# Per-group expert counting and block-table building moved into the drain of the batch pipeline, with the first shared-expert batches re-placed around it

A Trainium2 kernel in raw Bass, reviewed for correctness before it was run.

## The reference

~~~python
import numpy as np
import jax
import jax.numpy as jnp
def _softmax(x, axis=-1):
    return jax.nn.softmax(x, axis=axis)
def _gelu(x):
    return jax.nn.gelu(x, approximate=True)
def _silu(x):
    return jax.nn.silu(x)
def _sigmoid(x):
    return jax.nn.sigmoid(x)
def _layernorm(x, axis=-1, eps=1e-05):
    m = jnp.mean(x, axis=axis, keepdims=True)
    v = jnp.var(x, axis=axis, keepdims=True)
    return (x - m) / jnp.sqrt(v + eps)
def _scatter_add(tgt, idx, src, axis=0):
    return tgt.at[idx].add(src)
def _segment_sum(src, seg, n):
    return jax.ops.segment_sum(src, seg, n)
kernel_name = 'mk_adj_ffn_d1_adj_r2_e3c1ee'
def setup_inputs(seed: int=0):
    np.random.seed(seed)
    _w = jnp.asarray
    def _rec_inputs():
        import jax
        import jax.numpy as jnp
        _gk = jax.random.key(seed)
        x = -0.0002928 + 1 * jax.random.normal(jax.random.fold_in(_gk, 1), (16, 512, 128), jnp.float32)
        _w = (1.0 + jnp.arange(512, dtype=jnp.float32)) ** (-0.5)
        _w = _w / _w.mean()
        _pij = jnp.clip(0.00390625 * _w[:, None] * _w[None, :], 0.0, 1.0)
        _a = jax.random.uniform(jax.random.fold_in(_gk, 2), (16, 512, 512)) < _pij
        _af = _a.astype(jnp.float32)
        _af = _af * jax.random.uniform(jax.random.fold_in(_gk, 3), (16, 512, 512), jnp.float32, 0.05, 0.999995)
        adj = _af
        return (x, adj)
    x, adj = _rec_inputs()
    def _L0_gnn_setup():
        import jax, jax.numpy as jnp
        import numpy as np
        B, N, D = (4, 2048, 128)
        DENSITY = 0.02
        key = jax.random.key(seed)
        kx, ka1, ka2, kwt, kbt, kwh, kth = jax.random.split(key, 7)
        x = jax.random.normal(kx, (B, N, D), dtype=jnp.float32)
        mask = jax.random.uniform(ka1, (B, N, N)) < DENSITY
        vals = jax.random.uniform(ka2, (B, N, N), dtype=jnp.float32)
        adj = jnp.where(mask, vals, 0.0).astype(jnp.float32)
        s = 0.02
        W_t = s * jax.random.normal(kwt, (D, D), dtype=jnp.float32)
        b_t = s * jax.random.normal(kbt, (D,), dtype=jnp.float32)
        W_h = s * jax.random.normal(kwh, (D, D), dtype=jnp.float32)
        theta = s * jax.random.normal(kth, (D, D), dtype=jnp.float32)
        return {'x': x, 'adj': adj, 'W_t': W_t, 'b_t': b_t, 'W_h': W_h, 'theta': theta}
    _L0_gnn_all = _L0_gnn_setup()
    _L0_gnn_in = {k: v for k, v in _L0_gnn_all.items() if k in ('W_t', 'b_t', 'W_h', 'theta')}
    del _L0_gnn_all
    def _L0_ffn_setup():
        import jax, jax.numpy as jnp
        import numpy as np
        B, S, D, F, E, K = (8, 1024, 128, 512, 8, 2)
        key = jax.random.key(seed)
        ks = jax.random.split(key, 10)
        s = 0.02
        return {'x': jax.random.normal(ks[0], (B, S, D), dtype=jnp.float32), 'Wr': jax.random.normal(ks[1], (D, E), dtype=jnp.float32) * s, 'W1s': jax.random.normal(ks[2], (D, F), dtype=jnp.float32) * s, 'b1s': jnp.zeros((F,), dtype=jnp.float32), 'W2s': jax.random.normal(ks[3], (F, D), dtype=jnp.float32) * s, 'b2s': jnp.zeros((D,), dtype=jnp.float32), 'W1p': jax.random.normal(ks[4], (E, D, F), dtype=jnp.float32) * s, 'b1p': jnp.zeros((E, F), dtype=jnp.float32), 'W2p': jax.random.normal(ks[5], (E, F, D), dtype=jnp.float32) * s, 'b2p': jnp.zeros((E, D), dtype=jnp.float32)}
    _L0_ffn_all = _L0_ffn_setup()
    _L0_ffn_in = {k: v for k, v in _L0_ffn_all.items() if k in ('Wr', 'W1s', 'b1s', 'W2s', 'b2s', 'W1p', 'b1p', 'W2p', 'b2p')}
    del _L0_ffn_all
    return {'x': x, 'adj': adj, 'L0_gnn_W_t': _L0_gnn_in['W_t'], 'L0_gnn_b_t': _L0_gnn_in['b_t'], 'L0_gnn_W_h': _L0_gnn_in['W_h'], 'L0_gnn_theta': _L0_gnn_in['theta'], 'L0_ffn_Wr': _L0_ffn_in['Wr'], 'L0_ffn_W1s': _L0_ffn_in['W1s'], 'L0_ffn_b1s': _L0_ffn_in['b1s'], 'L0_ffn_W2s': _L0_ffn_in['W2s'], 'L0_ffn_b2s': _L0_ffn_in['b2s'], 'L0_ffn_W1p': _L0_ffn_in['W1p'], 'L0_ffn_b1p': _L0_ffn_in['b1p'], 'L0_ffn_W2p': _L0_ffn_in['W2p'], 'L0_ffn_b2p': _L0_ffn_in['b2p']}
def reference(x, adj, L0_gnn_W_t, L0_gnn_b_t, L0_gnn_W_h, L0_gnn_theta, L0_ffn_Wr, L0_ffn_W1s, L0_ffn_b1s, L0_ffn_W2s, L0_ffn_b2s, L0_ffn_W1p, L0_ffn_b1p, L0_ffn_W2p, L0_ffn_b2p):
    import jax
    import jax.numpy as jnp
    def _L0_gnn_ref(x, adj, W_t, b_t, W_h, theta):
        import jax, jax.numpy as jnp
        import numpy as np
        B, N, D = (4, 2048, 128)
        DENSITY = 0.02
        in_degrees = jnp.sum(adj, axis=-1)
        norm = jnp.power(in_degrees + 1e-06, -0.5)[..., None]
        f_hom = jnp.einsum('bnd,de->bne', x, theta) * norm
        f_hom = jnp.einsum('bnm,bmd->bnd', adj, f_hom) * norm
        f_het = jnp.einsum('bnd,de->bne', x, W_h)
        gate = jax.nn.sigmoid(jnp.einsum('bnd,de->bne', x, W_t) + b_t)
        out = gate * f_hom + (1.0 - gate) * f_het
        return jax.nn.elu(out)
    def _L0_ffn_ref(x, Wr, W1s, b1s, W2s, b2s, W1p, b1p, W2p, b2p):
        import jax, jax.numpy as jnp
        import numpy as np
        B, S, D, F, E, K = (8, 1024, 128, 512, 8, 2)
        gelu = lambda t: jax.nn.gelu(t, approximate=False)
        shared = gelu(x @ W1s + b1s) @ W2s + b2s
        rw = jax.nn.softmax(x @ Wr, axis=-1)
        topw, topi = jax.lax.top_k(rw, K)
        topw = topw / jnp.sum(topw, axis=-1, keepdims=True)
        mask = jnp.sum(jax.nn.one_hot(topi, E, dtype=topw.dtype) * topw[..., None], axis=-2)
        h = gelu(jnp.einsum('bsd,edf->bsef', x, W1p) + b1p)
        priv = jnp.einsum('bsef,efd->bsed', h, W2p) + b2p
        routed = jnp.einsum('bsed,bse->bsd', priv, mask)
        return shared + routed
    x = x + _L0_gnn_ref(_layernorm(x, axis=-1), adj, L0_gnn_W_t, L0_gnn_b_t, L0_gnn_W_h, L0_gnn_theta)
    x = x + _L0_ffn_ref(_layernorm(x, axis=-1), L0_ffn_Wr, L0_ffn_W1s, L0_ffn_b1s, L0_ffn_W2s, L0_ffn_b2s, L0_ffn_W1p, L0_ffn_b1p, L0_ffn_W2p, L0_ffn_b2p)
    return x
_drawn_inputs = setup_inputs
def setup_inputs(seed=0):
    import zlib
    import numpy as np
    out = dict(_drawn_inputs(seed))
    spreads = {'L0_ffn_b1s': (0.0, 0.8),
     'L0_ffn_b2s': (0.0, 0.8),
     'L0_ffn_b1p': (0.0, 0.8),
     'L0_ffn_b2p': (0.0, 2.0)}
    factors = {'L0_gnn_b_t': 5.716,
     'L0_gnn_W_h': 8.0,
     'L0_ffn_Wr': 8.0,
     'L0_ffn_W1s': 8.0,
     'L0_ffn_W2s': 8.0,
     'L0_ffn_W1p': 8.0,
     'L0_ffn_W2p': 8.0}
    for name, (base, spread) in spreads.items():
        noise = np.random.default_rng([zlib.crc32(name.encode()), seed]).standard_normal(out[name].shape)
        drawn = base * np.exp(spread * noise) if base else spread * noise
        out[name] = jnp.asarray(drawn.astype(out[name].dtype))
    for name, factor in factors.items():
        out[name] = (out[name] * factor).astype(out[name].dtype)
    return out
~~~

## The kernel before

This version passed the check below.

Parts that the change does not touch are left out, as marked.

~~~python
from contextlib import ExitStack
import concourse.bass as bass
from concourse import mybir
ALU = mybir.AluOpType
ACT = mybir.ActivationFunctionType
AX = mybir.AxisListType
F32 = mybir.dt.float32
F16 = mybir.dt.float16
I32 = mybir.dt.int32
P = 128
WS = 64.0
BLK = 256
GROUP_BATCHES = (10, 6)
GROUPS = len(GROUP_BATCHES)
RING = 11
AHEAD = 6
EARLY = 4
ADDS_IN_C = 4
BIG = 1.0e30
LN_EPS, DEG_EPS = 1e-5, 1e-6
HET = 5
MIX_HOM, MIX_OUT, MIX_ELU, MIX_X2, MIX_STATS, MIX = 4, 5, 6, 7, 8, 9
R_MASK, R_GAP, R_RANK_READ, R_IDX, ROUTE = 12, 13, 16, 19, 22
def build(nc, x, adj, W_t, b_t, W_h, theta, Wr, W1s, b1s, W2s, b2s, W1p, b1p, W2p, b2p, out):
    NB, S, D = x.shape
    T = S // P
    F = W1s.shape[1]
    FC = F // P
    E = Wr.shape[1]
    assert D == P and S == 512 and F == 512 and E == 8 and NB == sum(GROUP_BATCHES) and NB % 2 == EARLY % 2 == 0
    FIRST = [sum(GROUP_BATCHES[:g]) for g in range(GROUPS + 1)]
    REG = NB * S + BLK
    NBLKS = [(2 * n * S - E) // BLK + E for n in GROUP_BATCHES]
    NBLKS[-1] += sum(NBLKS) % 2
    BLK0 = [sum(NBLKS[:g]) for g in range(GROUPS + 1)]
    NK, MOST = sum(NBLKS), max(NBLKS)
    BG = max(GROUP_BATCHES)
    PADROW = E * REG
    MAXB = BG * S // BLK
    rows = nc.dram_tensor("expert_rows", (PADROW + BLK, 2 * D), F16, kind="Internal").ap()
    ys = [nc.dram_tensor(f"expert_out{g}", (NBLKS[g] * BLK, D), F32, kind="Internal").ap() for g in range(GROUPS)]
    xc_dram = nc.dram_tensor("xn2_t", (NB * P, 2 * S), F16, kind="Internal").ap()
    with ExitStack() as ctx:
        def sb(name, shape, dt=F32):
            return ctx.enter_context(nc.sbuf_tensor(name, shape, dt))
        def sem(name):
            return ctx.enter_context(nc.semaphore(name))
        def sem2(name):
            return [sem(name + "_even"), sem(name + "_odd")]
        ps = ctx.enter_context(nc.psum_tensor("ps", [P, 8, 512], F32))
# ... lines 51 to 152 left out
        proj_done, th_done, het_done, hom_done, mix, elu_min, elu_exp = (
            sem("proj_done"), sem("th_done"), sem("het_done"), sem("hom_done"), sem("mix"), sem("elu_min"), sem("elu_exp"))
        eps2, rsq2, xn2_done, high_done, low_done = sem("eps2"), sem("rsq2"), sem("xn2_done"), sem("high_done"), sem("low_done")
        xc_turned, xc_out, logits_done, gap_exp, rank_done, route, rows_go = (
            sem("xc_turned"), sem("xc_out"), sem("logits_done"), sem("gap_exp"), sem("rank_done"), sem("route"), sem("rows_go"))
        counted, count_done, pad_rows, tables, indices = sem("counted"), sem("count_done"), sem("pad_rows"), sem("tables"), sem("indices")
        rows_in, y_saved, rows_turned, xb_out = sem2("rows_in"), sem2("y_saved"), sem("rows_turned"), sem("xb_out")
        up_done, h_done, split_hi, split_done, down_done, y_part, y_done = (
            sem("up_done"), sem("h_done"), sem("split_hi"), sem("split_done"), sem("down_done"), sem("y_part"), sem("y_done"))
        xcb_in, out_saved, gathered = sem2("xcb_in"), sem("out_saved"), [sem(f"gathered{r}") for r in range(RING)]
        sh_up, sh_h, sh_split, sh_down, sh_comb, sh_add, wb_done = (
            sem("sh_up"), sem("sh_h"), sem("sh_split"), sem("sh_down"), sem("sh_comb"), sem("sh_add"), sem("wb_done"))
        TABLES = 11
        def back(half, par, n):
            q = (par - n) % 2
            h = half + (par - n - q) // 2
            return 2 * h + q, h, q
        def known(b):
            return isinstance(b, int)
        def parts(b):
            return [not (known(b) and not 0 <= b - n < NB) for n in range(5)]
        def steps(eng, body):
            for half in (0, 1):
                body(half)
            with eng.Fori(2, NB // 2 - 1) as half:
# ... lines 178 to 190 left out
        CUTS = {2: (0, 1), 3: (2, 3), NB - 1: (4,), NB: (5, 6), NB + 1: (7, 8)}
        def cut_in(step):
            return CUTS.get(step, ()) if known(step) else ()
        def cut_order(n):
# ... lines 195 to 197 left out
        def _(sp):
# ... lines 199 to 219 left out
            def keep_save(b, turn, p):
                sp.wait_ge(route, ROUTE * (b + 1))
                sp.dma_start(keep[:, bass.ds(b, 1), :], kp[:, p]).then_inc(keep_saved[p], 16)
            def body(half):
                for par in range(2):
                    b = back(half, par, 0)[0]
# ... lines 226 to 258 left out
            for src, dst in ((W_t, w_gnn[:, 0:D]), (W_h, w_gnn[:, D:2 * D]), (theta, w_gnn[:, 2 * D:3 * D]), (Wr, wr_f[:])):
                sp.dma_start(dst, src).then_inc(const_in, 16)
            sp.dma_start(bt_row[:], b_t.rearrange("(a d) -> a d", a=1)).then_inc(const_in, 16)
            steps(sp, body)
            sp.wait_ge(pad_rows, 1)
            for e in range(E):
                row = sp.value_load(tab_pad[0:1, e:e + 1], min_val=0, max_val=PADROW - BLK)
                sp.dma_start(rows[bass.ds(row, BLK), :].rearrange("(s p) c -> p s c", p=P), zeros16[:]).then_inc(pad_zeroed, 16)
            sp.wait_ge(tables, TABLES * GROUPS + 2)
            sp.wait_ge(pad_zeroed, 16 * E)
            sp.wait_ge(empty_zeroed, 16)
# ... lines 270 to 307 left out
        def _(pool):
            pool.memset(zeros16[:], 0.0).then_inc(const_made, 1)
            pool.memset(b1_rows[:], 0.0).then_inc(const_made, 1)
            pool.wait_ge(const_made, 2)
            pool.dma_start(b1_rows[0:E * FC, :], b1p.rearrange("e (c p) -> (e c) p", p=P)).then_inc(bias_in, 16)
            pool.dma_start(b1_rows[E * FC:(E + 1) * FC, :], b1s.rearrange("(c p) -> c p", p=P)).then_inc(bias_in, 16)
            pool.dma_start(b2[:], b2p.rearrange("(a e) d -> a e d", a=1).to_broadcast([P, E, D])).then_inc(bias_in, 16)
            pool.dma_start(b2s_bc[:], b2s.rearrange("(a d) -> a d", a=1).to_broadcast([P, D])).then_inc(bias_in, 16)
            pool.dma_start(rows[PADROW:PADROW + BLK, :].rearrange("(s p) c -> p s c", p=P), zeros16[:]).then_inc(empty_zeroed, 16)
            pool.memset(ident[:], 0.0).then_inc(const_made, 1)
            pool.memset(before[:], 1.0).then_inc(const_made, 1)
            pool.memset(ones16[:], 1.0).then_inc(const_made, 1)
            pool.memset(mhalf[:], -0.5).then_inc(const_made, 1)
            pool.memset(eps[:, :, 0:1], LN_EPS).then_inc(const_made, 1)
            pool.memset(eps[:, :, 1:2], DEG_EPS).then_inc(const_made, 1)
            pool.iota(iota_e[:], [[0, T], [1, E]], base=0, channel_multiplier=0, allow_small_or_imprecise_dtypes=True).then_inc(const_made, 1)
            pool.wait_ge(const_made, 9)
            pool.affine_select(out=ident[:], in_=ident[:], compare_op=ALU.not_equal, fill=1.0, base=0,
# ... lines 326 to 329 left out
            pool.tensor_copy(ident16[:], ident[:]).then_inc(const_made, 1)
            pool.iota(blk_iota[:], [[1, MOST]], base=0, channel_multiplier=0, allow_small_or_imprecise_dtypes=True).then_inc(const_made, 1)
            pool.iota(cap_iota[:], [[BLK, MAXB]], base=0, channel_multiplier=0, allow_small_or_imprecise_dtypes=True).then_inc(const_made, 1)
            pool.iota(reg_base[:], [[REG, E]], base=0, channel_multiplier=0, allow_small_or_imprecise_dtypes=True).then_inc(const_made, 1)
            pool.memset(prefix[:], 0.0).then_inc(const_made, 1)
            pool.memset(lower[:], 0.0).then_inc(const_made, 1)
# ... lines 336 to 353 left out
            def scatter(half, par):
                b, turn, p = back(half, par, 4)
                pool.wait_ge(low_done, b + 1)
                pool.wait_ge(high_done, b + 1)
                pool.wait_ge(route, ROUTE * b + R_IDX)
                pool.sem_inc(rows_go, 1)
                for j in range(2 * T):
# ... lines 361 to 385 left out
        def _(act):
# ... lines 387 to 525 left out
            for q in range(2):
                gelu(NK - 2 + q, q, False)
            act.wait_ge(split_done, NK)
            with act.Fori(EARLY // 2, NB // 2) as half:
                for q in range(2):
                    shared_gelu(2 * half + q, q, False)
        @block.vector
        def _(dve):
# ... lines 534 to 542 left out
            def normalise2_tile(half, par, t):
# ... lines 544 to 549 left out
                if t == T - 1:
                    last.then_inc(xn2_done, 1)
            def low(half, par):
                b, turn, p = back(half, par, 3)
                dve.wait_ge(high_done, b + 1)
                dve.tensor_tensor(xr[:, p, :, 1, :], xn2[:], xr[:, p, :, 0, :], ALU.subtract).then_inc(low_done, 1)
            def first_stats(half, par):
                b, turn, p = back(half, par, 0)
                dve.wait_ge(x_in[p], 16 * (turn + 1))
                for t in range(T):
                    last = dve.bn_stats(stats[:, t], xin[:, p, t])
                last.then_inc(stats1, 1)
            def first_stats_ready(half, par):
                b = back(half, par, 0)[0]
                dve.wait_ge(stats1, 2 * b + 1)
                if not (known(b) and b < 2):
                    dve.wait_ge(eps1, b - 1)
            def first_variances(half, par):
                b, turn, p = back(half, par, 0)
                for t in range(T):
                    last = dve.bn_aggr(mvd[:, p, t, 0:2], stats[:, t])
                last.then_inc(stats1, 1)
            def het_tile(half, par, t):
                b, turn, p = back(half, par, 1)
                dve.wait_ge(th_done, T * b + t + 1)
                dve.scalar_tensor_tensor(out=het[:, t], in0=th[:, t], scalar=1.0, in1=ps[:, 3 + t % 2, D:2 * D],
                                         op0=ALU.subtract, op1=ALU.mult).then_inc(het_done, 1)
            def gate_of(half, par):
                dve.tensor_scalar(gate[:], th[:], 0.5, 0.5, ALU.mult, ALU.add).then_inc(het_done, 1)
            def combine(half, par):
                b, turn, p = back(half, par, 2)
                m = MIX * b
                dve.wait_ge(het_done, HET * (b + 1))
                dve.wait_ge(hom_done, b + 1)
                for t in range(T):
                    dve.scalar_tensor_tensor(out=mix_o[:, t], in0=ps[:, 5, t * D:(t + 1) * D], scalar=rs1[:, p, t, 1:2],
                                             in1=gate[:, t], op0=ALU.mult, op1=ALU.mult).then_inc(mix, 1)
                dve.wait_ge(mix, m + MIX_HOM)
                dve.scalar_tensor_tensor(out=mix_o[:], in0=het[:], scalar=-0.5, in1=mix_o[:], op0=ALU.mult, op1=ALU.add).then_inc(mix, 1)
            def elu_max(half, par):
                b = back(half, par, 2)[0]
# ... lines 591 to 610 left out
            def second_variances(half, par):
# ... lines 612 to 614 left out
                last.then_inc(mix, 1)
            def choose(half, par, s1, s2, s3):
                b, turn, p = back(half, par, 3)
                r = ROUTE * b
                lg = ps[:, 7, 0:T * E].rearrange("p (t e) -> p t e", e=E)
                hot = [kp[:, p, k * T * E:(k + 1) * T * E].rearrange("p (t e) -> p t e", e=E) for k in range(2)]
                def less(logit, top, n):
                    dve.wait_ge(route, r + n)
                    dve.tensor_tensor(r_ne[:], logit, r_top[:, top].unsqueeze(2).to_broadcast([P, T, E]), ALU.is_lt).then_inc(route, 1)
                def candidates(n):
                    dve.wait_ge(route, r + n)
                    dve.scalar_tensor_tensor(out=r_cand[:], in0=r_ne[:], scalar=64.0, in1=iota_e[:], op0=ALU.mult, op1=ALU.add).then_inc(route, 1)
                def least(n):
                    dve.wait_ge(route, r + n)
                    dve.tensor_reduce(r_idx[:], r_cand[:], AX.X, ALU.min).then_inc(route, 1)
                def one_hot(k, n):
                    dve.wait_ge(route, r + n)
                    dve.tensor_tensor(hot[k], iota_e[:], r_idx[:].unsqueeze(2).to_broadcast([P, T, E]), ALU.is_equal).then_inc(route, 1)
                if s3:
                    dve.wait_ge(logits_done, b + 1)
                    if not (known(b) and b < 2):
                        dve.wait_ge(keep_saved[p], 16 * turn)
                    dve.tensor_reduce(r_top[:, 0], lg, AX.X, ALU.max).then_inc(route, 1)
                    less(lg, 0, 1)
                    candidates(2)
# ... lines 640 to 645 left out
                if s3:
                    dve.wait_ge(route, r + 5)
                    dve.scalar_tensor_tensor(out=r_l2[:], in0=hot[0], scalar=-BIG, in1=lg, op0=ALU.mult, op1=ALU.add).then_inc(route, 1)
                if s2:
                    residual(half, par)
                if s1:
                    het_tile(half, par, 1)
                if s3:
                    dve.wait_ge(route, r + 6)
                    dve.tensor_reduce(r_top[:, 1], r_l2[:], AX.X, ALU.max).then_inc(route, 1)
                if s2:
                    second_stats(half, par, (0, 1))
# ... lines 658 to 675 left out
                if s3:
                    dve.wait_ge(route, r + 11)
                    dve.tensor_tensor(r_mask[:, p], hot[0], hot[1], ALU.add).then_inc(route, 1)
                    dve.tensor_tensor(r_gap[:], r_top[:, 1], r_top[:, 0], ALU.subtract).then_inc(route, 1)
                    dve.wait_ge(route, r + 12)
                    dve.tensor_reduce(r_red[:], r_mask[:, p].rearrange("p t e -> p e t"), AX.X, ALU.add).then_inc(route, 1)
                if s1:
                    gate_of(half, par)
# ... lines 684 to 686 left out
            def place(half, par, s1, s3, s4):
# ... lines 688 to 694 left out
                if s4:
                    dve.wait_ge(rank_done, b + 1)
                    dve.tensor_tensor(r_pos[:], ps[:, 7, 64:64 + T * E].rearrange("p (t e) -> p t e", e=E),
                                      reg_base[:].unsqueeze(1).to_broadcast([P, T, E]), ALU.add).then_inc(route, 1)
                if s1:
                    normalise_tile(half, par, 2)
                if s4:
                    dve.wait_ge(route, r + 16)
                    dve.tensor_tensor(r_prod[:].rearrange("p (k t) e -> p k (t e)", k=2), hot2,
                                      r_pos[:].rearrange("p t e -> p (t e)").unsqueeze(1).to_broadcast([P, 2, T * E]), ALU.mult).then_inc(route, 1)
                if s1:
                    normalise_tile(half, par, 3)
                if s4:
                    dve.wait_ge(route, r + 17)
                    dve.tensor_reduce(pos, r_prod[:], AX.X, ALU.add).then_inc(route, 1)
                    if not (known(b) and b < 2):
                        dve.wait_ge(scattered[p], 16 * 2 * T * turn)
                    dve.wait_ge(route, r + R_IDX - 1)
                    dve.tensor_copy(idx[:, p], pos).then_inc(route, 1)
                    dve.wait_ge(gap_exp, b + 1)
                    dve.tensor_scalar(r_sum[:], r_exp[:], 1.0, WS, ALU.add, ALU.mult).then_inc(route, 1)
                    dve.wait_ge(route, r + 20)
                    dve.reciprocal(w[:, 0:T], r_sum[:]).then_inc(route, 1)
                if s3:
                    normalise2_tile(half, par, 0)
                    normalise2_tile(half, par, 1)
                if s4:
                    dve.wait_ge(route, r + 21)
                    dve.tensor_tensor(w[:, T:2 * T], w[:, 0:T], r_exp[:], ALU.mult).then_inc(route, 1)
                if s3:
                    normalise2_tile(half, par, 2)
                    normalise2_tile(half, par, 3)
            def shared_split(b):
                q = b % 2
                dve.wait_ge(sh_h, FC * (b + 1))
                if b >= 2:
                    dve.wait_ge(sh_down, b - 1)
                dve.tensor_tensor(h_lo[:, q], h_sb[:, q], h_hi[:, q], ALU.subtract).then_inc(sh_split, 1)
            def shared_out(b):
                dve.wait_ge(sh_down, b + 1)
                dve.wait_ge(x2_saved[b % 2], 16 * (b // 2 + 1))
                dve.scalar_tensor_tensor(out=x2_all[:, b], in0=ps[:, 4 + b % 2], scalar=1.0 / WS, in1=x2_all[:, b],
                                         op0=ALU.mult, op1=ALU.add).then_inc(sh_comb, 1)
            def cut_low(n):
                e, q = cut_order(n), n % 2
                dve.wait_ge(w_high, n + 1)
                dve.scalar_tensor_tensor(out=w1[:, e, 1, :], in0=w_stage[:, q, 0, :], scalar=WS, in1=w1[:, e, 0, :],
                                         op0=ALU.mult, op1=ALU.subtract)
                dve.scalar_tensor_tensor(out=w2[:, e, :, 1], in0=w_stage[:, q, 1, :].rearrange("p (c d) -> p c d", c=FC), scalar=WS,
                                         in1=w2[:, e, :, 0], op0=ALU.mult, op1=ALU.subtract).then_inc(w_low, 1)
            def body(half):
                for par in range(2):
                    b = back(half, par, 0)[0]
                    s0, s1, s2, s3, s4 = parts(b)
                    place(half, par, s1, s3, s4)
                    if s0:
                        first_stats(half, par)
                        first_stats_ready(half, par)
                    if s3:
                        low(half, par)
                    if s0:
                        first_variances(half, par)
                    if s2:
                        combine(half, par)
                    choose(half, par, s1, s2, s3)
                    for n in cut_in(b):
                        cut_low(n)
                    if known(b) and b == NB + 3:
                        shared_split(0)
                    if known(b) and b == 0:
                        cut_router_weights()
            def cut_router_weights():
                dve.wait_ge(const_in, 16 * 5)
                dve.wait_ge(bias_in, 16 * 4)
                dve.tensor_scalar(wr16[:, 0], wr_f[:], WS, None, ALU.mult).then_inc(setup_v, 1)
                dve.tensor_tensor(b2[:], b2[:], b2s_bc[:].unsqueeze(1).to_broadcast([P, E, D]), ALU.add).then_inc(setup_v, 1)
                dve.wait_ge(setup_v, 1)
                dve.scalar_tensor_tensor(out=wr16[:, 1], in0=wr_f[:], scalar=WS, in1=wr16[:, 0], op0=ALU.mult, op1=ALU.subtract).then_inc(setup_v, 1)
                dve.wait_ge(setup_v, 3)
                dve.tensor_scalar(b2[:], b2[:], WS, None, ALU.mult).then_inc(setup_v, 1)
            dve.wait_ge(const_in, 16 * 5)
            dve.tensor_copy(bt16[:, 0], bt_row[:]).then_inc(bt_cut, 1)
            dve.wait_ge(bt_cut, 1)
            dve.tensor_tensor(bt16[:, 1], bt_row[:], bt16[:, 0], ALU.subtract).then_inc(bt_cut, 1)
            steps(dve, body)
            def make_tables(g):
                m = TABLES * g
                own, n = [BLK0[g], BLK0[g + 1]], NBLKS[g]
                t_past, t_eraw, t_used, t_off, t_row, numbers = (t[:, 0:n] for t in (t_past_all, t_eraw_all, t_used_all, t_off_all, t_row_all, blk_iota))
                dve.tensor_tensor(t_cmp[:], cap_iota[:].unsqueeze(1).to_broadcast([P, E, MAXB]),
                                  t_cnt[:, g].unsqueeze(2).to_broadcast([P, E, MAXB]), ALU.is_lt).then_inc(tables, 1)
                dve.wait_ge(tables, m + 1)
                dve.tensor_reduce(t_nblk[:], t_cmp[:], AX.X, ALU.add).then_inc(tables, 1)
                dve.wait_ge(tables, m + 2)
                dve.tensor_tensor(t_low[:], lower[:], t_nblk[:].unsqueeze(1).to_broadcast([P, E, E]), ALU.mult).then_inc(tables, 1)
                dve.wait_ge(tables, m + 3)
                dve.tensor_reduce(t_start[:], t_low[:], AX.X, ALU.add).then_inc(tables, 1)
                dve.wait_ge(tables, m + 4)
                dve.tensor_tensor(t_end[:], t_start[:], t_nblk[:], ALU.add)
                dve.scalar_tensor_tensor(out=t_delta[:, g], in0=t_start[:], scalar=float(BLK), in1=t_first[:, g], op0=ALU.mult, op1=ALU.subtract).then_inc(tables, 1)
                dve.wait_ge(tables, m + 5)
                dve.tensor_tensor(t_past, t_end[:].unsqueeze(1).to_broadcast([P, n, E]),
                                  numbers.unsqueeze(2).to_broadcast([P, n, E]), ALU.is_le).then_inc(tables, 1)
                dve.wait_ge(tables, m + 6)
                dve.tensor_reduce(t_eraw, t_past, AX.X, ALU.add).then_inc(tables, 1)
                dve.wait_ge(tables, m + 7)
                dve.tensor_scalar(t_used, t_eraw, float(E), None, ALU.is_lt)
                dve.tensor_scalar(t_ef[:, own[0]:own[1]], t_eraw, float(E - 1), None, ALU.min)
                dve.tensor_tensor(t_past, t_eraw.unsqueeze(2).to_broadcast([P, n, E]),
                                  iota_e[:, 0, :].unsqueeze(1).to_broadcast([P, n, E]), ALU.is_equal)
                dve.tensor_scalar(t_row, numbers, float(BLK), float(-PADROW), ALU.mult, ALU.add).then_inc(tables, 1)
                dve.wait_ge(tables, m + 8)
                dve.tensor_tensor(t_past, t_past, t_delta[:, g].unsqueeze(1).to_broadcast([P, n, E]), ALU.mult)
                dve.tensor_tensor(t_row, t_row, t_used, ALU.mult).then_inc(tables, 1)
                dve.wait_ge(tables, m + 9)
                dve.tensor_reduce(t_off, t_past, AX.X, ALU.add).then_inc(tables, 1)
                dve.wait_ge(tables, m + 10)
                dve.scalar_tensor_tensor(out=tab_row[:, own[0]:own[1]], in0=t_row, scalar=float(PADROW), in1=t_off,
                                         op0=ALU.add, op1=ALU.subtract).then_inc(tables, 1)
            def make_indices(g):
                n = GROUP_BATCHES[g]
                y_prod, y_off = y_prod_all[:, 0:n * 2 * T], y_off_all[:, 0:n * 2 * T]
                dve.tensor_tensor(y_prod.rearrange("p (b k) e -> p b k e", b=n),
                                  keep[:, FIRST[g]:FIRST[g + 1], 0:2 * T * E].rearrange("p b (k e) -> p b k e", e=E),
                                  t_delta[:, g].unsqueeze(1).unsqueeze(1).to_broadcast([P, n, 2 * T, E]), ALU.mult).then_inc(indices, 1)
                dve.wait_ge(indices, 3 * g + 1)
                dve.tensor_reduce(y_off, y_prod, AX.X, ALU.add).then_inc(indices, 1)
                dve.wait_ge(indices, 3 * g + 2)
                dve.tensor_tensor(y_idx[:, g, 0:n * 2 * T].rearrange("p (b k) -> p b k", b=n), y_off.rearrange("p (b k) -> p b k", b=n),
                                  keep[:, FIRST[g]:FIRST[g + 1], 64:72], ALU.add).then_inc(indices, 1)
            def add_up(b):
                q, r = b % 2, b % RING
                dve.tensor_copy(wb[:, q], keep[:, b, 72:80]).then_inc(wb_done, 1)
                dve.wait_ge(gathered[r], 16 * 2 * T * (b // RING + 1))
                dve.wait_ge(wb_done, b + 1)
                for k in range(2):
                    if k == 1:
                        dve.wait_ge(sh_add, 2 * T * b + T)
                    for t in range(T):
                        a = x2_all[:, b, t * D:(t + 1) * D]
                        dve.scalar_tensor_tensor(out=a, in0=yg[:, r, k * T + t], scalar=wb[:, q, k * T + t:k * T + t + 1], in1=a,
                                                 op0=ALU.mult, op1=ALU.add).then_inc(sh_add, 1)
            for q in range(2):
                dve.wait_ge(keep_saved[q], 16 * NB // 2)
            for g in range(GROUPS):
                last = dve.tensor_reduce(t_sum[:, g], keep[:, FIRST[g]:FIRST[g + 1], 0:2 * T * E].rearrange("p b (k e) -> p e b k", e=E), AX.XY, ALU.add)
            last.then_inc(counted, 1)
            dve.tensor_copy(t_first[:, 0], reg_base[:]).then_inc(counted, 1)
            dve.memset(t_ef[:, NK:NK + 4], 0.0)
            dve.wait_ge(counted, 2)
            dve.tensor_copy(t_own[:], t_sum[:]).then_inc(counted, 1)
            dve.wait_ge(count_done, 1)
            dve.tensor_copy(t_cnt[:].rearrange("p g e -> p (g e)"), ps[:, 7, 128:128 + GROUPS * E]).then_inc(counted, 1)
            for g in range(GROUPS):
                dve.wait_ge(counted, 4 + g)
                dve.tensor_tensor(t_first[:, g + 1], t_first[:, g], t_cnt[:, g], ALU.add).then_inc(counted, 1)
            dve.wait_ge(counted, 4 + GROUPS)
            dve.tensor_copy(tab_pad[:], t_first[:, GROUPS]).then_inc(pad_rows, 1)
            for g in range(GROUPS):
                make_tables(g)
                shared_split(1 + g)
                shared_out(g)
            dve.tensor_copy(tab_e[:], t_ef[:, 0:NK])
            dve.scalar_tensor_tensor(out=t_pair[:], in0=t_ef[:, 1:NK + 3], scalar=float(E), in1=t_ef[:, 0:NK + 2], op0=ALU.mult, op1=ALU.add).then_inc(tables, 1)
            dve.wait_ge(tables, TABLES * GROUPS + 1)
            dve.scalar_tensor_tensor(out=tab_four[:], in0=t_pair[:, 2:NK + 2], scalar=float(E * E), in1=t_pair[:, 0:NK],
                                     op0=ALU.mult, op1=ALU.add).then_inc(tables, 1)
            for q in range(2):
                dve.wait_ge(x2_saved[q], 16 * NB // 2)
            for b in range(1 + GROUPS, EARLY):
                shared_split(b)
                shared_out(b - 1)
            shared_out(EARLY - 1)
            for g in range(GROUPS):
                make_indices(g)
            dve.wait_ge(sh_down, EARLY)
            def split(k, q, first):
# ... lines 872 to 875 left out
                dve.wait_ge(split_hi, k + 1)
                dve.tensor_tensor(h_lo[:, q, :, 0:BLK], h_sb[:, q, :, 0:BLK], h_hi[:, q, :, 0:BLK], ALU.subtract).then_inc(split_done, 1)
            def y_to_sbuf(k, turn, q, first):
                e = dve.value_load(tab_e[0:1, bass.ds(k, 1)], min_val=0, max_val=E - 1)
# ... lines 880 to 882 left out
                o = ps[:, 4 + q].rearrange("p (s h d) -> p s h d", s=2, h=2)
                dve.tensor_tensor(y_half[:, q], o[:, :, 1], b2[:, bass.ds(e, 1), :].to_broadcast([P, 2, D]), ALU.add).then_inc(y_part, 1)
                dve.wait_ge(y_part, k + 1)
                dve.tensor_tensor(y_sb[:, q], o[:, :, 0], y_half[:, q], ALU.add).then_inc(y_done, 1)
# ... lines 887 to 905 left out
            y_to_sbuf(NK - 1, NK // 2 - 1, 1, False)
            dve.wait_ge(down_done, NK)
            shared_split(EARLY)
            for i in range(NB - EARLY):
# ... lines 910 to 920 left out
        def _(pe):
# ... lines 922 to 949 left out
            def project(half, par, tiles):
                b, turn, p = back(half, par, 1)
                pe.wait_ge(xn_out, b + 1)
                for t in tiles:
# ... lines 954 to 958 left out
                    pe.matmul(ps[:, 3 + t % 2, 0:D], ones16[0:1, :], bt16[:, 0], start=False, stop=False)
                    pe.matmul(ps[:, 3 + t % 2, 0:D], ones16[0:1, :], bt16[:, 1], start=False, stop=True).then_inc(proj_done, 1)
            def logits(half, par):
                b, turn, p = back(half, par, 3)
                pe.wait_ge(xc_out, b + 1)
                if known(b) and b == 0:
                    pe.wait_ge(setup_v, 3)
                else:
                    pe.wait_ge(route, ROUTE * (b - 1) + R_RANK_READ)
                for t in range(T):
                    o = ps[:, 7, t * E:(t + 1) * E]
# ... lines 970 to 973 left out
                last.then_inc(logits_done, 1)
            def homophily(half, par):
                b, turn, p = back(half, par, 2)
                pe.wait_ge(adj_out, T * (b + 1))
                pe.wait_ge(th_done, T * (b + 1))
                if not (known(b) and b == 0):
                    pe.wait_ge(mix, MIX * (b - 1) + MIX_HOM)
                for t in range(T):
                    for j in range(T):
                        last = pe.matmul(ps[:, 5, t * D:(t + 1) * D], adj_t[:, j, t * P:(t + 1) * P], f_sb[:, j],
                                         start=(j == 0), stop=(j == T - 1))
                last.then_inc(hom_done, 1)
            def rank(half, par):
                b, turn, p = back(half, par, 3)
                pe.wait_ge(route, ROUTE * b + R_MASK)
                def o(t):
                    return ps[:, 7, 64 + t * E:64 + T * E]
                pe.matmul(o(0), before[:], r_mask[:, p].rearrange("p t e -> p (t e)"), start=True, stop=False)
                for t in range(T - 1):
                    for u in range(t + 1, T):
                        pe.matmul(ps[:, 7, 64 + u * E:64 + (u + 1) * E], ones16[:], r_mask[:, p, t], start=False, stop=False)
                for u in range(T):
                    last = pe.matmul(ps[:, 7, 64 + u * E:64 + (u + 1) * E], ones16[:], prefix[:, p], start=False, stop=(u == T - 1))
                last.then_inc(rank_done, 1)
            def body(half):
                for par in range(2):
                    b = back(half, par, 0)[0]
                    s0, s1, s2, s3, s4 = parts(b)
                    if s2:
                        homophily(half, par)
                    if s1:
                        turn_xn(half, par)
                    if s3:
                        turn_xc(half, par)
                    if s1:
                        turn_adj(half, par, 1, 2)
                        turn_adj(half, par, 1, 3)
                    if s3:
                        logits(half, par)
                    if s1:
                        project(half, par, (0, 1))
                    if s0:
                        turn_adj(half, par, 0, 0)
                    if s1:
                        project(half, par, (2, 3))
                    if s0:
                        turn_adj(half, par, 0, 1)
                    if s3:
                        rank(half, par)
                    if known(b) and b == 0:
                        pe.wait_ge(bias_in, 16 * 4)
                        pe.transpose(ps[:, 6, 0:P], b1_rows[:], ident[:]).then_inc(b1_turned, 1)
                    if known(b) and b == NB + 1:
# ... lines 1027 to 1030 left out
            def shared_up(b, q, turn, first):
                pe.wait_ge(xcb_in[q], 16 * (turn + 1))
                for c in range(FC):
# ... lines 1034 to 1037 left out
                    pe.matmul(ps[:, c], hi, xcb[:, q, 1], start=False, stop=False)
                    pe.matmul(ps[:, c], lo, xcb[:, q, 0], start=False, stop=True).then_inc(sh_up, 1)
            def shared_down(b, q, first):
                pe.wait_ge(sh_split, b + 1)
                if not first:
                    pe.wait_ge(sh_comb, b - 1)
                for t in range(T):
                    o = ps[:, 4 + q, t * D:(t + 1) * D]
                    for c in range(FC):
                        hh, hl = h_hi[:, q, c, t * P:(t + 1) * P], h_lo[:, q, c, t * P:(t + 1) * P]
                        pe.matmul(o, hh, w2[:, E, c, 0], start=(c == 0), stop=False)
                        pe.matmul(o, hh, w2[:, E, c, 1], start=False, stop=False)
                        last = pe.matmul(o, hl, w2[:, E, c, 0], start=False, stop=(c == FC - 1))
                last.then_inc(sh_down, 1)
            pe.wait_ge(const_made, 12)
            pe.wait_ge(const_in, 16 * 5)
            pe.wait_ge(bt_cut, 2)
            steps(pe, body)
            pe.wait_ge(counted, 3)
            last = pe.matmul(ps[:, 7, 128:128 + GROUPS * E], ones16[:], t_own[:].rearrange("p g e -> p (g e)"), start=True, stop=True)
            last.then_inc(count_done, 1)
            for b in range(EARLY):
                shared_down(b, b % 2, b < 2)
                if b + 2 < EARLY:
                    shared_up(b + 2, b % 2, b // 2 + 1, False)
            pe.wait_ge(tables, TABLES * GROUPS + 2)
            pe.wait_ge(w_low, E + 1)
            pe.wait_ge(sh_h, FC * EARLY)
            pe.wait_ge(sh_comb, EARLY)
            def expert(k):
                return pe.value_load(tab_e[0:1, bass.ds(k, 1)], min_val=0, max_val=E - 1)
            def turn_rows(k, turn, q, first):
                pe.wait_ge(rows_in[q], 16 * (turn + 1))
                if not first:
                    pe.wait_ge(xb_out, k - 1)
                for h in range(2):
# ... lines 1074 to 1119 left out
            for k in range(NK - 4, NK):
                if k + 2 < NK:
                    up(expert(k + 2), k + 2, k % 2, False)
                down(expert(k), k, k % 2, False)
            pe.wait_ge(h_done, 2 * NK)
            pe.wait_ge(y_done, NK)
            shared_up(EARLY, 0, EARLY // 2, True)
            with pe.Fori(EARLY // 2, NB // 2 - 1) as half:
# ... lines 1128 to 1134 left out
_INS = ['x', 'adj', 'L0_gnn_W_t', 'L0_gnn_b_t', 'L0_gnn_W_h', 'L0_gnn_theta', 'L0_ffn_Wr', 'L0_ffn_W1s', 'L0_ffn_b1s',
        'L0_ffn_W2s', 'L0_ffn_b2s', 'L0_ffn_W1p', 'L0_ffn_b1p', 'L0_ffn_W2p', 'L0_ffn_b2p']
_OUTS = [((16, 512, 128), 'float32')]
def kernel(**inputs):
# ... lines 1139 to 1144 left out
    for name in _INS:
        a = _np.ascontiguousarray(inputs[name])
        arrays[f"in_{name}_dram"] = a
        args.append(nc.dram_tensor(f"in_{name}_dram", a.shape, _mybir.dt.from_np(a.dtype), kind="ExternalInput").ap())
    for i, (shape, dtype) in enumerate(_OUTS):
        dt = _mybir.dt.from_np(_np.dtype(dtype))
        args.append(nc.dram_tensor(f"out_{i}_dram", shape, dt, kind="ExternalOutput").ap())
# ... lines 1152 to 1156 left out
~~~

## The change

The change stops counting both groups' expert tokens together after the last pipeline step. Group 0 (batches 0 to 9) is counted at step NB, its cross-partition sum runs on the tensor engine at step NB+1, and its block tables are built in the same step, while later batches are still being routed. Only group 1's count and tables then remain after the steps. The shared-expert split and combine calls are re-spaced on the vector engine so that `shared_down` and the last count overlap.

~~~diff
--- before.py
+++ after.py
@@ -161,8 +161,9 @@
             sem("up_done"), sem("h_done"), sem("split_hi"), sem("split_done"), sem("down_done"), sem("y_part"), sem("y_done"))
         xcb_in, out_saved, gathered = sem2("xcb_in"), sem("out_saved"), [sem(f"gathered{r}") for r in range(RING)]
         sh_up, sh_h, sh_split, sh_down, sh_comb, sh_add, wb_done = (
             sem("sh_up"), sem("sh_h"), sem("sh_split"), sem("sh_down"), sem("sh_comb"), sem("sh_add"), sem("wb_done"))
+        COUNTS = 4
         TABLES = 11
         def back(half, par, n):
             q = (par - n) % 2
             h = half + (par - n - q) // 2
@@ -710,8 +711,10 @@
                     if not (known(b) and b < 2):
                         dve.wait_ge(scattered[p], 16 * 2 * T * turn)
                     dve.wait_ge(route, r + R_IDX - 1)
                     dve.tensor_copy(idx[:, p], pos).then_inc(route, 1)
+                    if known(b) and b == NB - 1:
+                        shared_split(0)
                     dve.wait_ge(gap_exp, b + 1)
                     dve.tensor_scalar(r_sum[:], r_exp[:], 1.0, WS, ALU.add, ALU.mult).then_inc(route, 1)
                     dve.wait_ge(route, r + 20)
                     dve.reciprocal(w[:, 0:T], r_sum[:]).then_inc(route, 1)
@@ -741,43 +744,22 @@
                 dve.scalar_tensor_tensor(out=w1[:, e, 1, :], in0=w_stage[:, q, 0, :], scalar=WS, in1=w1[:, e, 0, :],
                                          op0=ALU.mult, op1=ALU.subtract)
                 dve.scalar_tensor_tensor(out=w2[:, e, :, 1], in0=w_stage[:, q, 1, :].rearrange("p (c d) -> p c d", c=FC), scalar=WS,
                                          in1=w2[:, e, :, 0], op0=ALU.mult, op1=ALU.subtract).then_inc(w_low, 1)
-            def body(half):
-                for par in range(2):
-                    b = back(half, par, 0)[0]
-                    s0, s1, s2, s3, s4 = parts(b)
-                    place(half, par, s1, s3, s4)
-                    if s0:
-                        first_stats(half, par)
-                        first_stats_ready(half, par)
-                    if s3:
-                        low(half, par)
-                    if s0:
-                        first_variances(half, par)
-                    if s2:
-                        combine(half, par)
-                    choose(half, par, s1, s2, s3)
-                    for n in cut_in(b):
-                        cut_low(n)
-                    if known(b) and b == NB + 3:
-                        shared_split(0)
-                    if known(b) and b == 0:
-                        cut_router_weights()
-            def cut_router_weights():
-                dve.wait_ge(const_in, 16 * 5)
-                dve.wait_ge(bias_in, 16 * 4)
-                dve.tensor_scalar(wr16[:, 0], wr_f[:], WS, None, ALU.mult).then_inc(setup_v, 1)
-                dve.tensor_tensor(b2[:], b2[:], b2s_bc[:].unsqueeze(1).to_broadcast([P, E, D]), ALU.add).then_inc(setup_v, 1)
-                dve.wait_ge(setup_v, 1)
-                dve.scalar_tensor_tensor(out=wr16[:, 1], in0=wr_f[:], scalar=WS, in1=wr16[:, 0], op0=ALU.mult, op1=ALU.subtract).then_inc(setup_v, 1)
-                dve.wait_ge(setup_v, 3)
-                dve.tensor_scalar(b2[:], b2[:], WS, None, ALU.mult).then_inc(setup_v, 1)
-            dve.wait_ge(const_in, 16 * 5)
-            dve.tensor_copy(bt16[:, 0], bt_row[:]).then_inc(bt_cut, 1)
-            dve.wait_ge(bt_cut, 1)
-            dve.tensor_tensor(bt16[:, 1], bt_row[:], bt16[:, 0], ALU.subtract).then_inc(bt_cut, 1)
-            steps(dve, body)
+            def count_own(g):
+                for q in range(2):
+                    dve.wait_ge(keep_saved[q], 16 * ((FIRST[g + 1] + 1 - q) // 2))
+                dve.tensor_reduce(t_sum[:, g], keep[:, FIRST[g]:FIRST[g + 1], 0:2 * T * E].rearrange("p b (k e) -> p e b k", e=E), AX.XY, ALU.add).then_inc(counted, 1)
+                if g == 0:
+                    dve.tensor_copy(t_first[:, 0], reg_base[:])
+                    dve.memset(t_ef[:, NK:NK + 4], 0.0)
+                dve.wait_ge(counted, COUNTS * g + 1)
+                dve.tensor_copy(t_own[:, g], t_sum[:, g]).then_inc(counted, 1)
+            def count_out(g):
+                dve.wait_ge(count_done, g + 1)
+                dve.tensor_copy(t_cnt[:, g], ps[:, 7, 128:128 + E]).then_inc(counted, 1)
+                dve.wait_ge(counted, COUNTS * g + 3)
+                dve.tensor_tensor(t_first[:, g + 1], t_first[:, g], t_cnt[:, g], ALU.add).then_inc(counted, 1)
             def make_tables(g):
                 m = TABLES * g
                 own, n = [BLK0[g], BLK0[g + 1]], NBLKS[g]
                 t_past, t_eraw, t_used, t_off, t_row, numbers = (t[:, 0:n] for t in (t_past_all, t_eraw_all, t_used_all, t_off_all, t_row_all, blk_iota))
@@ -810,8 +792,48 @@
                 dve.tensor_reduce(t_off, t_past, AX.X, ALU.add).then_inc(tables, 1)
                 dve.wait_ge(tables, m + 10)
                 dve.scalar_tensor_tensor(out=tab_row[:, own[0]:own[1]], in0=t_row, scalar=float(PADROW), in1=t_off,
                                          op0=ALU.add, op1=ALU.subtract).then_inc(tables, 1)
+            def body(half):
+                for par in range(2):
+                    b = back(half, par, 0)[0]
+                    s0, s1, s2, s3, s4 = parts(b)
+                    place(half, par, s1, s3, s4)
+                    if s0:
+                        first_stats(half, par)
+                        first_stats_ready(half, par)
+                    if s3:
+                        low(half, par)
+                    if s0:
+                        first_variances(half, par)
+                    if s2:
+                        combine(half, par)
+                    if known(b) and b == NB + 1:
+                        count_out(0)
+                    choose(half, par, s1, s2, s3)
+                    for n in cut_in(b):
+                        cut_low(n)
+                    if known(b) and b == NB:
+                        count_own(0)
+                    if known(b) and b == NB + 1:
+                        dve.wait_ge(counted, COUNTS)
+                        make_tables(0)
+                    if known(b) and b == 0:
+                        cut_router_weights()
+            def cut_router_weights():
+                dve.wait_ge(const_in, 16 * 5)
+                dve.wait_ge(bias_in, 16 * 4)
+                dve.tensor_scalar(wr16[:, 0], wr_f[:], WS, None, ALU.mult).then_inc(setup_v, 1)
+                dve.tensor_tensor(b2[:], b2[:], b2s_bc[:].unsqueeze(1).to_broadcast([P, E, D]), ALU.add).then_inc(setup_v, 1)
+                dve.wait_ge(setup_v, 1)
+                dve.scalar_tensor_tensor(out=wr16[:, 1], in0=wr_f[:], scalar=WS, in1=wr16[:, 0], op0=ALU.mult, op1=ALU.subtract).then_inc(setup_v, 1)
+                dve.wait_ge(setup_v, 3)
+                dve.tensor_scalar(b2[:], b2[:], WS, None, ALU.mult).then_inc(setup_v, 1)
+            dve.wait_ge(const_in, 16 * 5)
+            dve.tensor_copy(bt16[:, 0], bt_row[:]).then_inc(bt_cut, 1)
+            dve.wait_ge(bt_cut, 1)
+            dve.tensor_tensor(bt16[:, 1], bt_row[:], bt16[:, 0], ALU.subtract).then_inc(bt_cut, 1)
+            steps(dve, body)
             def make_indices(g):
                 n = GROUP_BATCHES[g]
                 y_prod, y_off = y_prod_all[:, 0:n * 2 * T], y_off_all[:, 0:n * 2 * T]
                 dve.tensor_tensor(y_prod.rearrange("p (b k) e -> p b k e", b=n),
@@ -833,28 +855,15 @@
                     for t in range(T):
                         a = x2_all[:, b, t * D:(t + 1) * D]
                         dve.scalar_tensor_tensor(out=a, in0=yg[:, r, k * T + t], scalar=wb[:, q, k * T + t:k * T + t + 1], in1=a,
                                                  op0=ALU.mult, op1=ALU.add).then_inc(sh_add, 1)
-            for q in range(2):
-                dve.wait_ge(keep_saved[q], 16 * NB // 2)
-            for g in range(GROUPS):
-                last = dve.tensor_reduce(t_sum[:, g], keep[:, FIRST[g]:FIRST[g + 1], 0:2 * T * E].rearrange("p b (k e) -> p e b k", e=E), AX.XY, ALU.add)
-            last.then_inc(counted, 1)
-            dve.tensor_copy(t_first[:, 0], reg_base[:]).then_inc(counted, 1)
-            dve.memset(t_ef[:, NK:NK + 4], 0.0)
-            dve.wait_ge(counted, 2)
-            dve.tensor_copy(t_own[:], t_sum[:]).then_inc(counted, 1)
-            dve.wait_ge(count_done, 1)
-            dve.tensor_copy(t_cnt[:].rearrange("p g e -> p (g e)"), ps[:, 7, 128:128 + GROUPS * E]).then_inc(counted, 1)
-            for g in range(GROUPS):
-                dve.wait_ge(counted, 4 + g)
-                dve.tensor_tensor(t_first[:, g + 1], t_first[:, g], t_cnt[:, g], ALU.add).then_inc(counted, 1)
-            dve.wait_ge(counted, 4 + GROUPS)
+            count_own(GROUPS - 1)
+            shared_split(1)
+            count_out(GROUPS - 1)
+            dve.wait_ge(counted, COUNTS * GROUPS)
             dve.tensor_copy(tab_pad[:], t_first[:, GROUPS]).then_inc(pad_rows, 1)
-            for g in range(GROUPS):
-                make_tables(g)
-                shared_split(1 + g)
-                shared_out(g)
+            make_tables(GROUPS - 1)
+            shared_out(0)
             dve.tensor_copy(tab_e[:], t_ef[:, 0:NK])
             dve.scalar_tensor_tensor(out=t_pair[:], in0=t_ef[:, 1:NK + 3], scalar=float(E), in1=t_ef[:, 0:NK + 2], op0=ALU.mult, op1=ALU.add).then_inc(tables, 1)
             dve.wait_ge(tables, TABLES * GROUPS + 1)
             dve.scalar_tensor_tensor(out=tab_four[:], in0=t_pair[:, 2:NK + 2], scalar=float(E * E), in1=t_pair[:, 0:NK],
@@ -982,8 +991,11 @@
                     for j in range(T):
                         last = pe.matmul(ps[:, 5, t * D:(t + 1) * D], adj_t[:, j, t * P:(t + 1) * P], f_sb[:, j],
                                          start=(j == 0), stop=(j == T - 1))
                 last.then_inc(hom_done, 1)
+            def count(g):
+                pe.wait_ge(counted, COUNTS * g + 2)
+                pe.matmul(ps[:, 7, 128:128 + E], ones16[:], t_own[:, g], start=True, stop=True).then_inc(count_done, 1)
             def rank(half, par):
                 b, turn, p = back(half, par, 3)
                 pe.wait_ge(route, ROUTE * b + R_MASK)
                 def o(t):
@@ -1007,8 +1019,11 @@
                         turn_xc(half, par)
                     if s1:
                         turn_adj(half, par, 1, 2)
                         turn_adj(half, par, 1, 3)
+                    if known(b) and b == NB + 1:
+                        pe.wait_ge(route, ROUTE * (NB - 3) + R_RANK_READ)
+                        count(0)
                     if s3:
                         logits(half, par)
                     if s1:
                         project(half, par, (0, 1))
@@ -1052,13 +1067,12 @@
             pe.wait_ge(const_made, 12)
             pe.wait_ge(const_in, 16 * 5)
             pe.wait_ge(bt_cut, 2)
             steps(pe, body)
-            pe.wait_ge(counted, 3)
-            last = pe.matmul(ps[:, 7, 128:128 + GROUPS * E], ones16[:], t_own[:].rearrange("p g e -> p (g e)"), start=True, stop=True)
-            last.then_inc(count_done, 1)
             for b in range(EARLY):
                 shared_down(b, b % 2, b < 2)
+                if b == 0:
+                    count(GROUPS - 1)
                 if b + 2 < EARLY:
                     shared_up(b + 2, b % 2, b // 2 + 1, False)
             pe.wait_ge(tables, TABLES * GROUPS + 2)
             pe.wait_ge(w_low, E + 1)
~~~

## The check

The check is the build for the chip, then a run in the instruction-level simulator with its race detector on. The run must end, and the outputs must be finite and agree with the reference within bounds. The ways it can end:

A. it passes
B. a data race: two accesses to the same memory (SBUF, PSUM or DRAM) that nothing orders, a PSUM bank conflict among them
C. a semaphore race: a wait that different increments can meet, or an increment or clear that is not ordered with a wait and can change what the wait sees
D. deadlock or hang: instructions wait on each other for ever, whether the build finds the cycle, the simulator stops, or the run times out
E. NaN or inf turns up in an output or on the way
F. wrong values: finite, but they differ from the reference by more than the check allows
G. a read of memory that was never written or still holds another tile's data, or an access out of bounds
H. the build refuses the kernel: no space, an operand or instruction that the hardware rules do not allow, or a check of the builder such as low-precision accumulation
I. the chip stops the program with an error

## The review, before the run

Constants: NB=16, T=4, FC=4, EARLY=4, FIRST=[0,10,16], NBLKS=[47,31], NK=78. Steps 14 to 19 have known numbers, so the `known(b)` hooks fire once each.

**`counted`.** Each group adds four: `t_sum`, `t_own`, `t_cnt`, `t_first`. The waits `COUNTS*g+1`, `+2` and `+3` and the final `COUNTS*GROUPS` = 8 agree with that. All increments come from the vector engine in order. Safe.

**`tables`.** There are still 11 per group, group 0 first, then two more. `make_tables(0)` follows a wait for `counted` 4. Safe.

**`keep` reads.** `count_own(0)` waits for 80 on both parities, which covers batches 0 to 9. `choose` has already waited for 96 on each by then. Later saves write other slots. Safe.

**Shapes and numerics.** `t_own[:, g]` and `t_cnt[:, g]` are [P, 8], matching `ps[:, 7, 128:136]`. Per-partition counts are at most 80, exact even in a 16-bit float. `start=True` in `count` interrupts no open accumulation group. Safe.

**`shared_split(0)` inside `place`.** Here `b` is the stage-4 batch, so it runs once, at step 19. It waits on `sh_h` ≥ 4. Nothing visible makes that depend on the later `r_sum` work.

**PSUM bank 7, step 17.** Three column ranges share this bank: logits at 0:32, rank at 64:96 and the count at 128:136.
- Tensor engine order is `turn_xc`, `count(0)`, then `logits` for batch 14.
- Vector engine order is `low`, `combine`, `count_out(0)` (reads 128:136), then `choose`, which waits for `logits_done`.
- `count(0)` is guarded against the earlier `r_pos` read by `pe.wait_ge(route, ROUTE * (NB - 3) + R_RANK_READ)`.
- `logits` then waits only for `xc_out` ≥ 15 and that same `route` value. Neither follows `count_out(0)`, and no tensor-engine wait before `logits` names `counted` ≥ 3.
- `xc_out` cannot depend on later vector work, because `choose` opens by waiting for those logits.

So the write to `ps[:, 7, 0:32]` and the read of `ps[:, 7, 128:136]` are unordered in one bank, on all partitions. The Trainium skill's PSUM page says such an access pair collides even at disjoint columns. The older code respects this: `logits` waits for `R_RANK_READ` although the columns differ and `rank`'s `R_MASK` wait already protects the old logits. The two accesses also lie near each other in time: `combine` on one side, the transpose and evacuation on the other.

**Shared-expert calls.** The old group loop made splits 1 and 2 and outs 0 and 1. The new code makes `shared_split(1)` and `shared_out(0)` only. The later loop `for b in range(1 + GROUPS, EARLY)` is unchanged, so it runs b=3 alone: `shared_split(3)`, `shared_out(2)`, then `shared_out(3)`. Split 2 and out 1 are gone.
- `sh_split` therefore reaches 3 (splits 0, 1 and 3).
- `shared_down(2)` passes its wait for 3 with batch 0's stale `h_lo[:, 0]`.
- `shared_down(3)` waits for `sh_split` 4.
- The vector engine waits in `shared_out(3)` for `sh_down` 4, before it can reach `shared_split(EARLY)`.

That is a cycle, so the run cannot end even if bank 7 is tolerated.

**Group 1's count.** `count(1)` waits for `counted` 6, after the last `r_pos` read. Later expert work waits on `tables`. Safe.

The least trusted place is bank 7 between `count_out(0)` and `logits` at step 17, because it comes before the certain stall. The order of failure depends on the detector treating a shared bank as a conflict; if it compares only bytes, the stall is what appears.

A 0.01, B 0.51, C 0.02, D 0.43, E 0.005, F 0.01, G 0.005, H 0.005, I 0.005

Forecast: B

## The result

The version failed with a data race.

~~~text
PsumBankConflict: PSUM bank conflict (core 0): PE WRITE(ps) and the earlier DVE READ(ps) both use PSUM bank 7, partitions 0-31, and nothing orders them: the earlier instruction is DVE instruction #910 and engine PE is only synchronized with DVE instructions through #904. Two engines may not access one 2048-byte PSUM bank within the same 32-partition quadrant at the same time, reads included and whether or not their bytes overlap (here partitions 0-127 on DVE and 0-127 on PE): the bank is one single-ported RAM per partition and the hardware does not arbitrate. On trn2 the NEFF runs to completion and NRT reports TRAINIUM_NC_ERROR_TYPE_PSUM_COLLISION (NRT_EXEC_COMPLETED_WITH_ERR, code 1004), a colliding read can return corrupted data and a colliding Activation or DVE write is mostly dropped; measured for every pairing of a PE write, an Activation read or write and a DVE read or write in one block, clean across quadrants and across banks. Order the two with a semaphore wait, or put them on different banks. (neuron-cc's scheduler fences such pairs, in a pass concourse does not run; Tile serializes the accesses to each PSUM bank.)
Prior Instruction I-3401 : DVE TensorCopy wait:S[count_done]>=1 out=[dt.float32@t_cnt_set:[[16, 128], [1, 8]]] in=[dt.float32@ps_set+3712:[[4096, 128], [1, 8]]]  update:S[counted]++1
Current Instruction I-5726 :  PE Matmult wait:S[route]>=302 out=[dt.float32@ps_set+3584:[[4096, 128], [1, 8]]] in=[dt.float16@wr16_set:[[16, 128], [1, 8]], dt.float16@xc_set:[[2048, 128], [1, 128]]] start_tensor_calc=True stop_tensor_calc=False tile_size=(128, 128) tile_position=(0, 0) 
~~~

## The repair

A later version passed the same check. Against the failing version:

~~~diff
--- before.py
+++ after.py
@@ -864,19 +864,19 @@
             make_tables(GROUPS - 1)
             shared_out(0)
             dve.tensor_copy(tab_e[:], t_ef[:, 0:NK])
             dve.scalar_tensor_tensor(out=t_pair[:], in0=t_ef[:, 1:NK + 3], scalar=float(E), in1=t_ef[:, 0:NK + 2], op0=ALU.mult, op1=ALU.add).then_inc(tables, 1)
             dve.wait_ge(tables, TABLES * GROUPS + 1)
             dve.scalar_tensor_tensor(out=tab_four[:], in0=t_pair[:, 2:NK + 2], scalar=float(E * E), in1=t_pair[:, 0:NK],
                                      op0=ALU.mult, op1=ALU.add).then_inc(tables, 1)
             for q in range(2):
                 dve.wait_ge(x2_saved[q], 16 * NB // 2)
-            for b in range(1 + GROUPS, EARLY):
+            for b in range(2, EARLY):
                 shared_split(b)
                 shared_out(b - 1)
             shared_out(EARLY - 1)
             for g in range(GROUPS):
                 make_indices(g)
             dve.wait_ge(sh_down, EARLY)
             def split(k, q, first):
                 dve.wait_ge(h_done, 2 * (k + 1))
                 if not first:
@@ -1014,23 +1014,22 @@
                     if s2:
                         homophily(half, par)
                     if s1:
                         turn_xn(half, par)
                     if s3:
                         turn_xc(half, par)
                     if s1:
                         turn_adj(half, par, 1, 2)
                         turn_adj(half, par, 1, 3)
-                    if known(b) and b == NB + 1:
-                        pe.wait_ge(route, ROUTE * (NB - 3) + R_RANK_READ)
-                        count(0)
                     if s3:
                         logits(half, par)
+                    if known(b) and b == NB + 1:
+                        count(0)
                     if s1:
                         project(half, par, (0, 1))
                     if s0:
                         turn_adj(half, par, 0, 0)
                     if s1:
                         project(half, par, (2, 3))
                     if s0:
                         turn_adj(half, par, 0, 1)
                     if s3:
~~~

## Which parts matter

Each of these was run through the same check:

- only the part of the repair at lines 873 to 873 (from `for b in range(1 + GROUPS, EARLY):`) of the failing version: failed with a data race, as before
- only the part of the repair at lines 1023 to 1028 (from `if known(b) and b == NB + 1:`) of the failing version: deadlocked ("DeadlockException: Deadlock detected! / simulate(): machine quiescent with 5 timeline(s) still parked — deadlock: /   core 0 I-1196: parked on SemWait { wait: SyncWait { sync_type: semaphore, id: 160, ant_name: Some("indices"), wait_mode: sem_ge_imm, wait_value: Some(3), wait_reg: None }, receive_overhead_ns: 8 }")

## Why

**The fault.** At step 17 (`b == NB + 1`) three column ranges share PSUM bank 7: the logits at 0:32, `rank` at 64:96, and the new count at 128:136.

The change placed `count(0)` before `logits` on the tensor engine. It placed `count_out(0)` after `combine` and before `choose` on the vector engine. `count_out(0)` copies `ps[:, 7, 128:128 + E]` to `t_cnt` and is released by `dve.wait_ge(count_done, g + 1)`.

Once `count(0)` has finished, two things may proceed together:

- The vector engine reads 128:136 and then raises `counted` to 3.
- The tensor engine starts `logits` for batch 14, which writes from column 0.

`logits` waits for `xc_out` and for `ROUTE * (b - 1) + R_RANK_READ`, which is 22·13 + 16 = 302. That value is raised by the `r_pos` read in `place`, which stands before `count_out(0)` in the vector engine's order. No wait named there covers the copy.

The message agrees in each number. The prior instruction is the `TensorCopy` to `t_cnt` from `ps_set+3712`, and 3712 = 7·512 + 128. The current one is the matmul into `ps_set+3584`, the start of bank 7, with `wait:S[route]>=302`. The tensor engine knew vector instructions only through #904, and the copy is #910. The bytes are disjoint, but the bank and all partitions are shared.

**What removes it.** The repair puts `count(0)` after `logits`. The tensor engine then writes logits and count in its own order, and `count_done` orders both before the copy. `choose` follows the copy, so its logits read also comes after the count's write.

The next tensor-engine write to the bank is `rank`. It waits for `ROUTE * b + R_MASK`, which `choose` raises after the copy. This is a cure, since every pair in the code shown is now ordered, and the repaired version passed.

The deleted `pe.wait_ge(route, ROUTE * (NB - 3) + R_RANK_READ)` asked for the same 302 that `logits` already waits for, so nothing is lost.

**The other hunk.** `for b in range(2, EARLY):` has nothing to do with the race: alone, it failed with the race as before. It mends a second fault that lay behind. With only the `count(0)` hunk the run deadlocked.

The old group loop had made splits 1 and 2 and outs 0 and 1. The change kept `shared_split(1)` and `shared_out(0)`, while `range(1 + GROUPS, EARLY)` still starts at 3.

- On the vector engine the splits are 0, 1 and 3, so `sh_split` stands at 3. Next come `shared_out(2)` and `shared_out(3)`, which waits for `sh_down` ≥ 4. `make_indices` and `shared_split(EARLY)` stand later.
- On the tensor engine `shared_down(3)` waits for `sh_split` ≥ 4 before it can raise `sh_down` to 4.

Each waits for the other. The printed waiter, on `indices` ≥ 3, fits this: the third increment comes from `make_indices(0)`, which the vector engine never reaches. Starting at 2 restores split 2 and out 1.

**Not settled.** The deadlock message prints one of five parked timelines, so the stops at `shared_out(3)` and `shared_down(3)` are read from the code. Which line waits on `indices` ≥ 3, and which instruction is #904, is not shown.

## On a chip

The Trainium skill's PSUM page says that a TensorE write and a VectorE read in one bank and quadrant at the same time raise a collision error, with status 1004, and that the read can return wrong data even at disjoint columns; here that could spoil `t_cnt` and the block tables built from it. Nothing shown says whether the two accesses would actually coincide in time on a chip. The missing split would, by the code, stall this version there too.

## The review in hindsight

The review was right, both on the letter and on the pair of instructions. The deciding step was listing the columns of bank 7 at step 17 and asking which tensor-engine wait before `logits` follows `count_out(0)`. It found that `logits` itself waits only for `xc_out` and the `route` value of the earlier `r_pos` read, and that no earlier tensor-engine wait names `counted` ≥ 3.

It also treated the bank, not the bytes, as the unit of conflict, and it noted that the older `R_RANK_READ` wait already followed that rule.

The second fault was worked out by counting the splits (0, 1 and 3 against a wait for 4). The run with only the `count(0)` part repaired confirmed that the program then deadlocks. The review left open which fault would show first, and gave the two letters nearly equal chances; the run settled that the race is reported first.

## What to carry to other kernels

When a matmul and its read-back are moved into a running pipeline, list every user of that PSUM bank in the step and its neighbours, whatever columns it uses. Find for each tensor-engine write the wait that follows the last access by another engine, and for each such access the wait that follows the tensor-engine writes before it. Placing the new write after an existing one can let an existing chain of waits order all the accesses.

When calls are taken out of a loop, recount which indices are still covered by later loops whose bounds depended on it. A repair of the first reported fault can uncover a stall that was there all along.
